# A change to a kernel

A Trainium2 kernel in raw Bass. Each change is traced through the code before it is run; then its result is given, and at the end why.

## The inputs

From the reference program:

~~~python
kernel_name = 'mk_flamingo_gated_d1_seqx_r2_639a69'
~~~

The reference program's inputs, by name, type and shape:

~~~text
x: float32 [2, 1024, 2048]
ctx_4096: float32 [2, 2048, 2048]
g_xattn: float32 [1]
g_ffn: float32 [1]
L0_xattn_x1_scale: float32 [1]
L0_xattn_x1_zp: float32 [1]
L0_xattn_x2_scale: float32 [1]
L0_xattn_x2_zp: float32 [1]
L0_ffn_weight: float32 [2048, 2048]
~~~

## The kernel

This version passes the check below.

~~~python
import concourse.bass as bass
from concourse import mybir
from contextlib import ExitStack
def flamingo_gated_block(nc, x, ctx, g_xattn, g_ffn, s1, z1, s2, z2, weight, out):
    f32, bf16 = mybir.dt.float32, mybir.dt.bfloat16
    i8, i16, i32 = mybir.dt.int8, mybir.dt.int16, mybir.dt.int32
    ALU, ACT, AX = mybir.AluOpType, mybir.ActivationFunctionType, mybir.AxisListType
    P = 128
    B, S, D = x.shape
    M = S // P
    K = D // P
    NC = 512
    C = D // NC
    U = C * M
    KP = 2
    PIECES = K // KP
    PW = KP * NC
    NB = 4
    WT = D // P
    TP = 3
    HELD = WT // 2
    TPC = NC // P
    EPS, FLOOR, QP = 1e-5, 1e-5, 127.0
    assert K == WT and M == 2 * NB and K * P == D and ctx.shape == (B, D, D)
    def unit(b, ffn, c, m):
        return (2 * b + ffn) * U + (c // 2) * 2 * M + (m // NB) * 2 * NB + (c % 2) * NB + m % NB
    UPPER = C * PIECES
    AGAIN = UPPER + 2 * HELD
    LATER = AGAIN + 2 * HELD
    def ctx_item(piece):
        return piece if piece < UPPER else LATER + piece - UPPER
    def turn_ln1(b, m):
        return m if b == 0 else 4 * M + m
    def turn_ln2(b, m):
        return (M + m if m < NB else 2 * M + m) if b == 0 else 5 * M + m
    def turn_w(t):
        return M + NB + t if t < HELD else 2 * M + t
    def times(n):
        return sum(1 for i in range(n % TP, n + 1, TP) if not turn_w(HELD) <= i <= turn_w(WT - 1))
    def turned(n):
        return 16 * (n // 2 + 1)
    def again_item(t, half):
        return AGAIN + 2 * (t - HELD) + half
    LN1_OPS, LN2_OPS, PEAK_OPS = 8, 7, 5
    x_t = x.rearrange("b (m p) d -> (b m) p d", p=P)
    out_t = out.rearrange("b (m p) d -> (b m) p d", p=P)
    ctx_t = ctx.rearrange("b (g p i) n -> b g p i n", p=P, i=KP)
    w_t = weight.rearrange("(t p) i -> t p i", p=P)
    es = ExitStack()
    with es:
        def sb(name, shape, dt):
            return es.enter_context(nc.sbuf_tensor(name, shape, dt))
        def sem(name):
            return es.enter_context(nc.semaphore(name))
        h = sb("h", [P, M, D], f32)
        lhs = sb("lhs", [P, M, K, P], bf16)
        q2 = sb("q2", [P, 2, K, NC], bf16)
        tw = sb("tw", [P, C, K, NC], bf16)
        w_held = tw[:, :, :, :].rearrange("p c k n -> p (c k n)").bitcast(f32)
        ring = sb("ring", [P, NB, PW], f32)
        ctx_i8 = sb("ctx_i8", [P, NB, PW], i8)
        tile_i8 = sb("tile_i8", [P, TP, D], i8)
        turned_i8 = sb("turned_i8", [P, 2, D // 2], i16)
        smalls = sb("smalls", [P, 360], f32)
        taken = [0]
        def small(*shape):
            n = shape[0] * (shape[1] if len(shape) > 1 else 1)
            taken[0] += n
            ap = smalls[:, taken[0] - n:taken[0]]
            return ap.rearrange("p (a n) -> p a n", n=shape[1]) if len(shape) > 1 else ap
        raw = small(6)
        th = small(2)
        dz = small(2)
        inv_s = small(2)
        two_inv = small(1)
        gain1 = small(1)
        gate2 = small(1)
        minus_dz = small(2)
        rest = small(2, 2)
        parts = small(3).bitcast(bf16).rearrange("p (i z) -> p i z", z=2)
        odd = small(2)
        odd_sum = small(1)
        odd_zero = small(1).bitcast(i32)
        stats = small(M, 6 * C)
        a1, b1 = small(M), small(M)
        a2, b2 = small(M), small(M)
        half_amax = small(M)
        gain2 = small(M)
        mv, ve, sd, rs, tsd = ([small(2 if i == 0 else 1) for _ in range(2)] for i in range(5))
        hr1 = small(1)
        hr2, nb2 = small(M), small(M)
        amax = small(1)
        inv_amax = small(1)
        w_part = small(2 * HELD + HELD)
        w_sum = small(1)
        w_all = small(1)
        w_mean = small(1)
        w_scale = small(1)
        gate_w = small(1)
        acc = [es.enter_context(nc.psum_tensor(f"acc{i}", [P, NC], f32)) for i in range(NB)]
        spare = es.enter_context(nc.psum_tensor("spare", [P, D], f32))
        gates_in = sem("gates_in")
        quant_in = sem("quant_in")
        x0_in = [sem(f"x0_in{c}") for c in range(C)]
        x_in = [sem(f"x_in{j}") for j in range(NB)]
        ring_in = [sem(f"ring_in{j}") for j in range(NB)]
        held_in = [sem(f"held_in{t}") for t in range(HELD)]
        ring_used = [sem(f"ring_used{j}") for j in range(NB)]
        consts = sem("consts")
        zero_parts = sem("zero_parts")
        tanh_done = sem("tanh_done")
        ctx_ready = sem("ctx_ready")
        ln1 = sem("ln1")
        ln2 = sem("ln2")
        sqrt1 = sem("sqrt1")
        sqrt2 = sem("sqrt2")
        peak = sem("peak")
        half_ln = sem("half_ln")
        i8_ready = [sem(f"i8_ready{j}") for j in range(TP)]
        turn_done = [sem(f"turn_done{j}") for j in range(2)]
        lhs_x = sem("lhs_x")
        lhs_h = sem("lhs_h")
        tw_ready = sem("tw_ready")
        held_abs = sem("held_abs")
        w_steps = sem("w_steps")
        w_all_done = sem("w_all_done")
        acc_done = sem("acc_done")
        acc_free = sem("acc_free")
        gain2_done = sem("gain2_done")
        stored = [sem(f"stored{j}") for j in range(NB)]
        block = es.enter_context(nc.Block())
        def flat(ap):
            return ap.rearrange("p a n -> p (a n)")
        def converted(n):
            for b in range(B):
                for m in range(M):
                    if n == turn_ln1(b, m):
                        return lhs_x, b * M + m + 1
                    if n == turn_ln2(b, m):
                        return lhs_h, b * M + m + 1
            return tw_ready, next(t for t in range(WT) if n == turn_w(t)) + 1
        def pairs_apart(n):
            return turned_i8[:, n % 2, :].bitcast(i8).rearrange("p (g q i) -> p g i q", q=P, i=2)
        def landed(eng, i):
            eng.wait_ge(ring_in[i % NB], 16 * (i // NB + 1))
        @block.sync
        def _(sp):
            loads = []
            def pace(landing, value, size):
                behind = 0
                for earlier, reached, its_size in reversed(loads):
                    if behind >= 2:
                        sp.wait_ge(earlier, reached)
                        break
                    behind += its_size
                loads.append((landing, value, size))
            def load_x(b, m):
                pace(x_in[m % NB], 32 * (2 * b + m // NB + (m % NB > 0)), 2)
                if m > NB:
                    sp.wait_ge(x_in[m % NB], 32 * (2 * b + 1))
                for cols in (slice(0, PW), slice(PW, D)):
                    sp.dma_start(h[:, m, cols], x_t[b * M + m][:, cols]).then_inc(x_in[m % NB], 16)
            def load_item(i, src):
                pace(ring_in[i % NB], 16 * (i // NB + 1), 1)
                if i >= NB:
                    sp.wait_ge(ring_used[i % NB], i // NB)
                place = ring[:, i % NB, :]
                sp.dma_start(place if len(src.shape) == 2 else place.rearrange("p (k n) -> p k n", k=KP),
                             src).then_inc(ring_in[i % NB], 16)
            def load_ctx(piece):
                b, c, p = piece // (C * PIECES), piece // PIECES % C, piece % PIECES
                load_item(ctx_item(piece), ctx_t[b, p, :, :, c * NC:(c + 1) * NC])
            def load_upper(first, n):
                load_item(first + n, w_t[HELD + n // 2][:, n % 2 * PW:(n % 2 + 1) * PW])
            def load_held(t):
                pace(held_in[t], 32, 2)
                for s in range(0, D, PW):
                    sp.dma_start(w_held[:, t * D + s:t * D + s + PW], w_t[t][:, s:s + PW]).then_inc(held_in[t], 16)
            def store(b, pair, m):
                cols = slice(pair * 2 * NC, (pair + 1) * 2 * NC)
                sp.wait_ge(acc_free, NB + 1 + unit(b, 1, 2 * pair + 1, m))
                sp.dma_start(out_t[b * M + m][:, cols], h[:, m, cols]).then_inc(stored[m % NB], 16)
            for c in range(C):
                sp.dma_start(h[:, 0, c * NC:(c + 1) * NC], x_t[0][:, c * NC:(c + 1) * NC]).then_inc(x0_in[c], 16)
            for n, v in enumerate((g_xattn, g_ffn)):
                sp.dma_start(raw[:, n:n + 1], v.rearrange("(a n) -> a n", a=1).to_broadcast([P, 1])).then_inc(gates_in, 16)
            def load_pieces(first, end):
                for piece in range(first, end):
                    load_ctx(piece)
            load_pieces(0, 2)
            load_x(0, 1)
            load_pieces(2, 4)
            load_x(0, 2)
            load_pieces(4, 7)
            load_x(0, 3)
            load_pieces(7, 12)
            load_x(0, 4)
            load_pieces(12, 16)
            for m in range(NB + 1, M):
                load_x(0, m)
            load_pieces(16, 20)
            for t in (0, 1, 2):
                load_held(t)
            load_pieces(20, 24)
            for t in (3, 4):
                load_held(t)
            load_pieces(24, 28)
            for t in (5, 6):
                load_held(t)
            load_pieces(28, 32)
            load_held(7)
            for n in range(2 * HELD):
                load_upper(UPPER, n)
            for n in range(NB):
                load_upper(AGAIN, n)
            for j in range(NB):
                for n in range(3):
                    load_upper(AGAIN, NB + 3 * j + n)
                store(0, 0, j)
            load_pieces(UPPER, UPPER + 2 * PIECES)
            for j in range(NB):
                store(0, 0, NB + j)
            for half in range(2):
                for j in range(NB + 1):
                    m = half * NB + j
                    if j < NB:
                        store(0, 1, m)
                    if j:
                        sp.wait_ge(stored[j - 1], 16 * (3 + half))
                        load_x(1, m - 1)
            load_pieces(UPPER + 2 * PIECES, UPPER + 4 * PIECES)
            with sp.Fori(0, 2) as pair:
                with sp.Fori(0, 2) as half:
                    for j in range(NB):
                        sp.wait_ge(acc_free, pair * (2 * M) + half * (2 * NB) + (NB + 1 + unit(1, 1, 1, j)))
                        cols = bass.ds(pair * (2 * NC), 2 * NC)
                        sp.dma_start(out_t[bass.ds(half * NB + (M + j), 1), :, cols].rearrange("o p d -> p (o d)"),
                                     flat(h[:, bass.ds(half * NB + j, 1), cols])).then_inc(stored[j], 16)
            for j in range(NB):
                sp.wait_ge(stored[j], 16 * B * 4)
        @block.gpsimd
        def _(pool):
            def quant(n, tile, scale, offset):
                if n >= TP:
                    pool.wait_ge(turn_done[(n - TP) % 2], turned(n - TP))
                nc.gpsimd.tensor_scalar(tile_i8[:, n % TP, :], tile, scale, offset,
                                        ALU.mult, ALU.add).then_inc(i8_ready[n % TP], 1)
            def quant1(b, m):
                pool.wait_ge(ln1, (b * M + m + 1) * LN1_OPS)
                quant(turn_ln1(b, m), h[:, m, :], a1[:, m:m + 1], b1[:, m:m + 1])
            def quant2(b, m):
                pool.wait_ge(peak, (b * M + m + 1) * PEAK_OPS)
                quant(turn_ln2(b, m), h[:, m, :], a2[:, m:m + 1], b2[:, m:m + 1])
            def ctx_quant(piece):
                i = ctx_item(piece)
                landed(pool, i)
                pool.wait_ge(ctx_ready, piece - (NB - 1))
                nc.gpsimd.tensor_scalar(ctx_i8[:, piece % NB, :], ring[:, i % NB, :], inv_s[:, 1:2], dz[:, 1:2],
                                        ALU.mult, ALU.add).then_inc(ring_used[i % NB], 1)
            def held_quant(t):
                quant(turn_w(t), w_held[:, t * D:(t + 1) * D], w_scale[:, 0:1], 0.0)
            def again_quant(t):
                n = turn_w(t)
                pool.wait_ge(turn_done[(n - TP) % 2], turned(n - TP))
                for half in range(2):
                    i = again_item(t, half)
                    landed(pool, i)
                    nc.gpsimd.tensor_scalar(tile_i8[:, n % TP, half * PW:(half + 1) * PW], ring[:, i % NB, :],
                                            w_scale[:, 0:1], 0.0, ALU.mult, ALU.add).then_inc(ring_used[i % NB], 1)
            def step(count, ins):
                count[0] += 1
                ins.then_inc(zero_parts, 1)
                pool.wait_ge(zero_parts, count[0])
            pool.wait_ge(consts, 1)
            G, n = nc.gpsimd, [0]
            step(n, G.tensor_scalar(minus_dz[:, :], dz[:, :], -1.0, 0.0, ALU.mult, ALU.add))
            step(n, G.tensor_copy(parts[:, 0, :], minus_dz[:, :]))
            step(n, G.tensor_tensor(rest[:, 0, :], minus_dz[:, :], parts[:, 0, :], ALU.subtract))
            step(n, G.tensor_copy(parts[:, 1, :], rest[:, 0, :]))
            step(n, G.tensor_tensor(rest[:, 1, :], rest[:, 0, :], parts[:, 1, :], ALU.subtract))
            step(n, G.tensor_copy(parts[:, 2, :], rest[:, 1, :]))
            step(n, G.tensor_tensor(odd[:, :], dz[:, :], dz[:, :], ALU.mult))
            step(n, G.tensor_tensor(odd_sum[:, :], odd[:, 0:1], odd[:, 1:2], ALU.add))
            step(n, G.tensor_scalar(odd_zero[:, :], odd_sum[:, :], 0.0, None, ALU.is_gt))
            for m in range(NB):
                quant1(0, m)
            for piece in range(PIECES, 2 * PIECES):
                ctx_quant(piece)
            for m in range(NB, M):
                quant1(0, m)
            for piece in range(2 * PIECES, 4 * PIECES):
                ctx_quant(piece)
            for m in range(NB - 1):
                quant2(0, m)
            pool.wait_ge(w_steps, 1)
            nc.gpsimd.partition_all_reduce(w_all[:, :], w_sum[:, :], P, bass.bass_isa.ReduceOp.add).then_inc(w_all_done, 1)
            quant2(0, NB - 1)
            pool.wait_ge(w_steps, 3)
            for t in range(1, HELD, 2):
                held_quant(t)
            for m in range(NB, M):
                quant2(0, m)
            for t in range(HELD + 1, WT, 2):
                again_quant(t)
            for piece in range(4 * PIECES, 6 * PIECES):
                ctx_quant(piece)
            for m in range(M):
                quant1(1, m)
            for piece in range(6 * PIECES, 8 * PIECES):
                ctx_quant(piece)
            for m in range(M):
                quant2(1, m)
        @block.scalar
        def _(act):
            for n, v in enumerate((z1, z2, s1, s2)):
                act.dma_start(raw[:, 2 + n:3 + n], v.rearrange("(a n) -> a n", a=1).to_broadcast([P, 1])).then_inc(quant_in, 16)
            act.wait_ge(gates_in, 2 * 16)
            nc.scalar.activation(th[:, :], raw[:, 0:2], ACT.Tanh).then_inc(tanh_done, 1)
            def ctx_quant(piece):
                i = ctx_item(piece)
                landed(act, i)
                if piece >= NB:
                    act.wait_ge(ctx_ready, piece - (NB - 1))
                nc.scalar.activation(ctx_i8[:, piece % NB, :], ring[:, i % NB, :], ACT.Identity,
                                     bias=dz[:, 1:2], scale=inv_s[:, 1:2]).then_inc(ring_used[i % NB], 1)
            def ctx_bf(piece):
                i, chunk, p = ctx_item(piece), piece // PIECES, piece % PIECES
                act.wait_ge(ring_used[i % NB], i // NB + 1)
                if chunk >= 2:
                    act.wait_ge(acc_done, unit((chunk - 2) // C, 0, (chunk - 2) % C, M - 1) + 1)
                nc.scalar.activation(flat(q2[:, chunk % 2, p * KP:(p + 1) * KP, :]), ctx_i8[:, piece % NB, :],
                                     ACT.Copy).then_inc(ctx_ready, 1)
            def ctx_pieces(first, end):
                ctx_quant(first)
                for piece in range(first, end):
                    if piece + 1 < end:
                        ctx_quant(piece + 1)
                    ctx_bf(piece)
            def ctx_chunk(chunk):
                for p in range(PIECES):
                    ctx_bf(chunk * PIECES + p)
            def deviation1(b, m):
                act.wait_ge(ln1, (b * M + m) * LN1_OPS + 3)
                nc.scalar.activation(sd[0][:, :], ve[0][:, :], ACT.Sqrt).then_inc(sqrt1, 1)
            def deviation2(b, m):
                act.wait_ge(ln2, (b * M + m) * LN2_OPS + 3)
                nc.scalar.activation(sd[1][:, :], ve[1][:, :], ACT.Sqrt).then_inc(sqrt2, 1)
            def halve(b, m):
                t = b * M + m
                act.wait_ge(ln2, (t + 1) * LN2_OPS)
                if t:
                    act.wait_ge(peak, (t - 1) * PEAK_OPS + 1)
                else:
                    act.wait_ge(held_abs, HELD)
                nc.scalar.activation(spare[:, :], h[:, m, :], ACT.Identity,
                                     bias=nb2[:, m:m + 1], scale=hr2[:, m:m + 1]).then_inc(half_ln, 1)
            def turn(n):
                if n >= 2:
                    act.wait_ge(*converted(n - 2))
                act.dma_start_transpose(turned_i8[:, n % 2, :].rearrange("p (g q) -> p g q", q=P),
                                        tile_i8[:, n % TP, :].bitcast(i16)).then_inc(turn_done[n % 2], 16)
            def turn_whole(n):
                act.wait_ge(i8_ready[n % TP], times(n))
                turn(n)
            def turn1(b, m):
                turn_whole(turn_ln1(b, m))
            def turn2(b, m):
                turn_whole(turn_ln2(b, m))
            def ln_h_bf(b, m):
                n = turn_ln2(b, m)
                act.wait_ge(turn_done[n % 2], turned(n))
                act.wait_ge(acc_done, unit(b, 0, C - 1, m) + 1)
                nc.scalar.activation(lhs[:, m, :, :].rearrange("p (g i) q -> p g i q", i=2), pairs_apart(n),
                                     ACT.Copy).then_inc(lhs_h, 1)
            def turn_weight(t):
                if t < HELD:
                    turn_whole(turn_w(t))
                else:
                    for half in range(2):
                        i = again_item(t, half)
                        act.wait_ge(ring_used[i % NB], i // NB + 1)
                    turn(turn_w(t))
            def upper_sum(*halves):
                for n in halves:
                    i = UPPER + n
                    landed(act, i)
                    place = ring[:, i % NB, :]
                    nc.scalar.activation(place, place, ACT.Abs, accum_out=w_part[:, n:n + 1]).then_inc(ring_used[i % NB], 1)
            def held_sum(t):
                act.wait_ge(held_in[t], 32)
                if t:
                    act.wait_ge(held_abs, t)
                nc.scalar.activation(spare[:, :], w_held[:, t * D:(t + 1) * D], ACT.Abs,
                                     accum_out=w_part[:, 2 * HELD + t:2 * HELD + t + 1]).then_inc(held_abs, 1)
            def held_quant(t):
                n = turn_w(t)
                act.wait_ge(turn_done[(n - TP) % 2], turned(n - TP))
                act.wait_ge(w_steps, 3)
                nc.scalar.activation(tile_i8[:, n % TP, :], w_held[:, t * D:(t + 1) * D], ACT.Identity,
                                     scale=w_scale[:, 0:1]).then_inc(i8_ready[n % TP], 1)
            def again_quant(t):
                n = turn_w(t)
                act.wait_ge(turn_done[(n - TP) % 2], turned(n - TP))
                for half in range(2):
                    i = again_item(t, half)
                    landed(act, i)
                    nc.scalar.activation(tile_i8[:, n % TP, half * PW:(half + 1) * PW], ring[:, i % NB, :], ACT.Identity,
                                         scale=w_scale[:, 0:1]).then_inc(ring_used[i % NB], 1)
            deviation1(0, 0)
            ctx_pieces(0, 2)
            turn1(0, 0)
            deviation1(0, 1)
            ctx_pieces(2, 4)
            turn1(0, 1)
            deviation1(0, 2)
            ctx_pieces(4, 7)
            turn1(0, 2)
            deviation1(0, 3)
            ctx_pieces(7, 8)
            turn1(0, 3)
            for piece in range(8, 14):
                ctx_bf(piece)
            deviation1(0, 4)
            for piece in range(14, 16):
                ctx_bf(piece)
            for m in range(NB + 1, M):
                deviation1(0, m)
                turn1(0, m - 1)
            turn1(0, M - 1)
            for t in (0, 1, 2):
                held_sum(t)
            ctx_chunk(2)
            for t in (3, 4):
                held_sum(t)
            ctx_chunk(3)
            for t in (5, 6, 7):
                held_sum(t)
            for m in range(NB):
                upper_sum(4 * m)
                deviation2(0, m)
                upper_sum(4 * m + 1)
                upper_sum(4 * m + 2)
                halve(0, m)
                if m >= 1:
                    turn2(0, m - 1)
                upper_sum(4 * m + 3)
                if m >= 2:
                    ln_h_bf(0, m - 2)
            held_quant(0)
            turn2(0, 3)
            ln_h_bf(0, 2)
            turn_weight(0)
            deviation2(0, 4)
            ln_h_bf(0, 3)
            halve(0, 4)
            turn_weight(1)
            held_quant(2)
            deviation2(0, 5)
            turn_weight(2)
            turn_weight(3)
            halve(0, 5)
            held_quant(4)
            deviation2(0, 6)
            turn_weight(4)
            turn_weight(5)
            halve(0, 6)
            held_quant(6)
            deviation2(0, 7)
            turn_weight(6)
            turn_weight(7)
            halve(0, 7)
            turn2(0, 4)
            turn2(0, 5)
            ln_h_bf(0, 4)
            turn2(0, 6)
            ln_h_bf(0, 5)
            again_quant(8)
            turn2(0, 7)
            ln_h_bf(0, 6)
            turn_weight(8)
            ln_h_bf(0, 7)
            turn_weight(9)
            for t in range(HELD + 2, WT, 2):
                again_quant(t)
                turn_weight(t)
                turn_weight(t + 1)
            ctx_chunk(4)
            ctx_chunk(5)
            for half in range(2):
                for j in range(NB):
                    m = half * NB + j
                    deviation1(1, m)
                    if j:
                        turn1(1, m - 1)
                turn1(1, m)
            ctx_chunk(6)
            ctx_chunk(7)
            for half in range(2):
                for j in range(NB):
                    m = half * NB + j
                    deviation2(1, m)
                    halve(1, m)
                    if j >= 1:
                        turn2(1, m - 1)
                    if j >= 2:
                        ln_h_bf(1, m - 2)
                turn2(1, m)
                ln_h_bf(1, m - 1)
                ln_h_bf(1, m)
        @block.tensor
        def _(pe):
            pe.wait_ge(zero_parts, 9)
            other_zero = pe.value_load(odd_zero[0:1, 0:1], min_val=0, max_val=1)
            def zero_point_terms(bank, m, cc):
                with pe.Fori(0, K) as k:
                    mk = lhs[:, bass.ds(m, 1), bass.ds(k, 1), :].rearrange("p a b n -> p (a b n)")
                    ck = q2[:, bass.ds(cc, 1), bass.ds(k, 1), :].rearrange("p a b n -> p (a b n)")
                    ones = [[parts[:, i, z:z + 1] for i in range(3)] for z in range(2)]
                    for i in range(3):
                        nc.tensor.matmul(bank, ones[0][i].to_broadcast([P, P]), ck, start=False, stop=False)
                        nc.tensor.matmul(bank, mk, ones[1][i].to_broadcast([P, NC]), start=False, stop=False)
                        for o in range(3):
                            nc.tensor.matmul(bank, ones[0][i].to_broadcast([P, P]), ones[1][o].to_broadcast([P, NC]),
                                             start=False, stop=False)
            for b in range(B):
                with pe.Fori(0, 2) as pair, pe.Fori(0, 2) as half, pe.Fori(0, 2) as cc:
                    for j in range(NB):
                        m = half * NB + j
                        pe.wait_ge(lhs_x, half * NB + (b * M + j + 1))
                        pe.wait_ge(acc_free, pair * (2 * M) + half * (2 * NB) + cc * NB + (unit(b, 0, 0, j) + 1))
                        for k in range(K):
                            if j == 0 and k % KP == 0:
                                pe.wait_ge(ctx_ready, pair * (2 * PIECES) + cc * PIECES + (b * C * PIECES + k // KP + 1))
                            if k == K - 1:
                                with pe.If(other_zero != 0):
                                    zero_point_terms(acc[j][:, :], m, cc)
                            done = nc.tensor.matmul(acc[j][:, :], flat(lhs[:, bass.ds(m, 1), k, :]), flat(q2[:, bass.ds(cc, 1), k, :]),
                                                    start=(k == 0), stop=(k == K - 1))
                        done.then_inc(acc_done, 1)
                with pe.Fori(0, 2) as pair, pe.Fori(0, 2) as half, pe.Fori(0, 2) as cc:
                    for j in range(NB):
                        m = half * NB + j
                        if b == 0 and j == 0:
                            pe.wait_ge(tw_ready, pair * (2 * TPC) + cc * TPC + TPC)
                        pe.wait_ge(lhs_h, half * NB + (b * M + j + 1))
                        pe.wait_ge(acc_free, pair * (2 * M) + half * (2 * NB) + cc * NB + (unit(b, 1, 0, j) + 1))
                        for k in range(K):
                            done = nc.tensor.matmul(acc[j][:, :], flat(lhs[:, bass.ds(m, 1), k, :]),
                                                    flat(tw[:, bass.ds(pair * 2 + cc, 1), k, :]),
                                                    start=(k == 0), stop=(k == K - 1))
                        done.then_inc(acc_done, 1)
        @block.vector
        def _(dve):
            V = nc.vector
            def step(count, s, ins):
                count[0] += 1
                ins.then_inc(s, 1)
                dve.wait_ge(s, count[0])
            V.memset(gate_w[:, :], 0.0).then_inc(acc_free, NB)
            dve.wait_ge(quant_in, 4 * 16)
            n_const = [0]
            step(n_const, consts, V.tensor_scalar(dz[:, :], raw[:, 2:4], -128.0, None, ALU.add))
            step(n_const, consts, V.reciprocal(inv_s[:, :], raw[:, 4:6]))
            step(n_const, consts, V.tensor_scalar(two_inv[:, :], inv_s[:, 0:1], 2.0, None, ALU.mult))
            def gains():
                dve.wait_ge(tanh_done, 1)
                n = n_const
                step(n, consts, V.tensor_scalar(gain1[:, :], th[:, 0:1], raw[:, 4:5], raw[:, 5:6], ALU.mult, ALU.mult))
                step(n, consts, V.tensor_scalar(gate2[:, :], th[:, 1:2], 2.0 / QP, None, ALU.mult))
            def half_rstd(n, s, i, out, done, count):
                dve.wait_ge(done, count)
                step(n, s, V.reciprocal(rs[i][:, :], sd[i][:, :]))
                step(n, s, V.scalar_tensor_tensor(out=tsd[i][:, :], in0=rs[i][:, :], scalar=ve[i][:, 0:1],
                                                  in1=sd[i][:, :], op0=ALU.mult, op1=ALU.add))
                step(n, s, V.reciprocal(out, tsd[i][:, :]))
            def ln_x_var(b, m):
                if b or m:
                    dve.wait_ge(x_in[m % NB], 32 * (2 * b + m // NB + (1 if m % NB else 0)))
                n = [(b * M + m) * LN1_OPS]
                for c in range(C):
                    if b == m == 0:
                        dve.wait_ge(x0_in[c], 16)
                    last = V.bn_stats(stats[:, m, 6 * c:6 * c + 6], h[:, m, c * NC:(c + 1) * NC])
                step(n, ln1, last)
                step(n, ln1, V.bn_aggr(mv[0][:, :], stats[:, m, :]))
                step(n, ln1, V.tensor_scalar(ve[0][:, :], mv[0][:, 1:2], EPS, None, ALU.add))
            def ln_x_scale(b, m):
                n = [(b * M + m) * LN1_OPS + 3]
                half_rstd(n, ln1, 0, hr1[:, :], sqrt1, b * M + m + 1)
                step(n, ln1, V.tensor_scalar(a1[:, m:m + 1], hr1[:, :], two_inv[:, 0:1], None, ALU.mult))
                step(n, ln1, V.scalar_tensor_tensor(out=b1[:, m:m + 1], in0=mv[0][:, 0:1], scalar=a1[:, m:m + 1], in1=dz[:, 0:1],
                                                    op0=ALU.mult, op1=ALU.subtract, reverse1=True))
            def ln_h_var(b, m):
                n = [(b * M + m) * LN2_OPS + 1]
                dve.wait_ge(ln2, n[0])
                step(n, ln2, V.bn_aggr(mv[1][:, :], stats[:, m, :]))
                step(n, ln2, V.tensor_scalar(ve[1][:, :], mv[1][:, 1:2], EPS, None, ALU.add))
            def ln_h_scale(b, m):
                n = [(b * M + m) * LN2_OPS + 3]
                half_rstd(n, ln2, 1, hr2[:, m:m + 1], sqrt2, b * M + m + 1)
                step(n, ln2, V.tensor_scalar(nb2[:, m:m + 1], mv[1][:, 0:1], hr2[:, m:m + 1], -1.0, ALU.mult, ALU.mult))
            def ln_h_peak(b, m):
                t = b * M + m
                n = [t * PEAK_OPS]
                dve.wait_ge(half_ln, t + 1)
                step(n, peak, V.tensor_reduce(amax[:, :], spare[:, :], AX.X, ALU.max, apply_absolute_value=True))
                step(n, peak, V.tensor_scalar(half_amax[:, m:m + 1], amax[:, :], FLOOR / 2, None, ALU.max))
                step(n, peak, V.reciprocal(inv_amax[:, :], half_amax[:, m:m + 1]))
                step(n, peak, V.tensor_scalar(a2[:, m:m + 1], hr2[:, m:m + 1], inv_amax[:, 0:1], QP, ALU.mult, ALU.mult))
                step(n, peak, V.tensor_scalar(b2[:, m:m + 1], nb2[:, m:m + 1], inv_amax[:, 0:1], QP, ALU.mult, ALU.mult))
            def ln_x_bf(b, m):
                n = turn_ln1(b, m)
                dve.wait_ge(turn_done[n % 2], turned(n))
                V.tensor_copy(lhs[:, m, :, :].rearrange("p (g i) q -> p g i q", i=2), pairs_apart(n)).then_inc(lhs_x, 1)
            def weight_bf(t):
                c = t // TPC
                if t % TPC == 0:
                    for n in (turn_w(2 * c), turn_w(2 * c + 1)):
                        dve.wait_ge(i8_ready[n % TP], times(n))
                n = turn_w(t)
                dve.wait_ge(turn_done[n % 2], turned(n))
                V.tensor_scalar(tw[:, c, :, t % TPC * P:(t % TPC + 1) * P].rearrange("p (g i) q -> p g i q", i=2),
                                pairs_apart(n), 1.0, -1.0, ALU.min, ALU.max).then_inc(tw_ready, 1)
            def add_xattn(b, c, m):
                u = unit(b, 0, c, m)
                hc = h[:, m, c * NC:(c + 1) * NC]
                dve.wait_ge(acc_done, u + 1)
                V.scalar_tensor_tensor(out=hc, in0=acc[m % NB][:, :], scalar=gain1[:, 0:1], in1=hc,
                                       op0=ALU.mult, op1=ALU.add).then_inc(acc_free, 1)
                dve.wait_ge(acc_free, u + NB + 1)
                last = V.bn_stats(stats[:, m, 6 * c:6 * c + 6], hc)
                if c == C - 1:
                    last.then_inc(ln2, 1)
            def add_ffn(b, c, m, u=None):
                if u is None:
                    u, hc, gain = unit(b, 1, c, m), h[:, m, c * NC:(c + 1) * NC], gain2[:, m:m + 1]
                    bank = acc[m % NB]
                    if c == 0:
                        V.tensor_scalar(gain, half_amax[:, m:m + 1], gate_w[:, 0:1], None, ALU.mult).then_inc(gain2_done, 1)
                        dve.wait_ge(gain2_done, b * M + m + 1)
                dve.wait_ge(acc_done, u + 1)
                V.scalar_tensor_tensor(out=hc, in0=bank[:, :], scalar=gain, in1=hc,
                                       op0=ALU.mult, op1=ALU.add).then_inc(acc_free, 1)
            def weight_scale():
                dve.wait_ge(held_abs, HELD)
                for j in range(NB):
                    dve.wait_ge(ring_used[j], AGAIN // NB)
                n = [0]
                step(n, w_steps, V.tensor_reduce(w_sum[:, :], w_part[:, :], AX.X, ALU.add))
                dve.wait_ge(w_all_done, 1)
                step(n, w_steps, V.tensor_scalar(w_mean[:, :], w_all[:, :], 1.0 / (D * D), EPS, ALU.mult, ALU.max))
                step(n, w_steps, V.reciprocal(w_scale[:, :], w_mean[:, :]))
                step(n, w_steps, V.tensor_scalar(gate_w[:, :], w_mean[:, :], gate2[:, 0:1], None, ALU.mult))
            A, Z = range(NB), range(NB, M)
            def second_pair(b):
                for half in (A, Z):
                    for m in half:
                        add_xattn(b, 2, m)
                        if m == NB:
                            if b == 0:
                                weight_scale()
                            ln_h_peak(b, m - 1)
                    for m in half:
                        add_xattn(b, 3, m)
                        ln_h_var(b, m)
                        if m % NB:
                            ln_h_peak(b, m - 1)
                        ln_h_scale(b, m)
                        if b == 0 and m >= NB:
                            weight_bf(2 * (m - NB))
                            weight_bf(2 * (m - NB) + 1)
                ln_h_peak(b, M - 1)
            def ln_x(b, m):
                ln_x_var(b, m)
                ln_x_scale(b, m)
            for m in A:
                ln_x(0, m)
                if m == 0:
                    gains()
                else:
                    ln_x_bf(0, m - 1)
            add_xattn(0, 0, 0)
            ln_x_bf(0, NB - 1)
            ln_x(0, 4)
            add_xattn(0, 0, 1)
            add_xattn(0, 0, 2)
            ln_x(0, 5)
            add_xattn(0, 0, 3)
            ln_x_bf(0, 4)
            ln_x(0, 6)
            add_xattn(0, 1, 0)
            ln_x_bf(0, 5)
            ln_x(0, 7)
            add_xattn(0, 1, 1)
            ln_x_bf(0, 6)
            add_xattn(0, 1, 2)
            ln_x_bf(0, 7)
            add_xattn(0, 1, 3)
            for c in (0, 1):
                for m in Z:
                    add_xattn(0, c, m)
            second_pair(0)
            for m in A:
                add_ffn(0, 0, m)
            for m in A:
                add_ffn(0, 1, m)
                weight_bf(HELD + m)
            for m in Z:
                add_ffn(0, 0, m)
                weight_bf(HELD + m)
            for m in Z:
                add_ffn(0, 1, m)
            for c in (2, 3):
                for m in A:
                    add_ffn(0, c, m)
            for m in Z:
                add_ffn(0, 2, m)
                ln_x(1, m - NB)
                if m >= NB + 2:
                    ln_x_bf(1, m - NB - 2)
            for m in Z:
                add_ffn(0, 3, m)
                if m < NB + 2:
                    ln_x_bf(1, m - NB + 2)
            for m in A[:NB - 1]:
                add_xattn(1, 0, m)
            ln_x_var(1, NB)
            add_xattn(1, 0, NB - 1)
            ln_x_scale(1, NB)
            ln_x_var(1, NB + 1)
            add_xattn(1, 1, 0)
            ln_x_scale(1, NB + 1)
            ln_x_var(1, NB + 2)
            add_xattn(1, 1, 1)
            ln_x_scale(1, NB + 2)
            ln_x_bf(1, NB)
            ln_x_var(1, NB + 3)
            add_xattn(1, 1, 2)
            ln_x_scale(1, NB + 3)
            ln_x_bf(1, NB + 1)
            add_xattn(1, 1, 3)
            ln_x_bf(1, NB + 2)
            add_xattn(1, 0, NB)
            ln_x_bf(1, NB + 3)
            for m in Z[1:]:
                add_xattn(1, 0, m)
            for m in Z:
                add_xattn(1, 1, m)
            second_pair(1)
            for half in (A, Z):
                for c in (0, 1):
                    for m in half:
                        add_ffn(1, c, m)
            for half in (A, Z):
                for c in (2, 3):
                    for m in half:
                        add_ffn(1, c, m)
_INS = ["x", "ctx_4096", "g_xattn", "g_ffn", "L0_xattn_x1_scale", "L0_xattn_x1_zp", "L0_xattn_x2_scale",
        "L0_xattn_x2_zp", "L0_ffn_weight"]
def kernel(**inputs):
    import numpy as np
    import concourse.bacc as bacc
    from concourse.bass_utils import run_bass_kernel_spmd
    nc = bacc.Bacc("TRN2", target_bir_lowering=False, num_devices=1, dynamic_dma_scratch_size=64)
    arrays, args = {}, []
    for name in _INS:
        a = np.ascontiguousarray(inputs[name])
        arrays[f"in_{name}"] = a
        args.append(nc.dram_tensor(f"in_{name}", a.shape, mybir.dt.from_np(a.dtype), kind="ExternalInput").ap())
    shape = np.asarray(inputs["x"]).shape
    out = nc.dram_tensor("out", shape, mybir.dt.float32, kind="ExternalOutput").ap()
    flamingo_gated_block(nc, args[0], args[1], args[2], args[3], args[4], args[5], args[6], args[7], args[8], out)
    return run_bass_kernel_spmd(nc, [arrays], core_ids=[0]).results[0]["out"]
~~~

## The check

Each version is built for the chip and then run in the instruction-level simulator with its race detector on. The run must end, and the outputs must be finite and agree with the reference within bounds. A version can fail by a data race, a semaphore race, a deadlock, NaN or inf, wrong values, a read of memory that it has not written, or a refusal by the build. The simulator fills memory that was never written with NaN and refuses most reads of bytes that still belong to an earlier tile.

## Change 1, to the kernel above

~~~diff
--- before.py
+++ after.py
@@ -143,6 +143,17 @@
             return turned_i8[:, n % 2, :].bitcast(i8).rearrange("p (g q i) -> p g i q", q=P, i=2)
         def landed(eng, i):
             eng.wait_ge(ring_in[i % NB], 16 * (i // NB + 1))
+        def turn(eng, n):
+            if turn_w(HELD) <= n <= turn_w(WT - 1):
+                for half in range(2):
+                    i = again_item(n - turn_w(0) - NB, half)
+                    eng.wait_ge(ring_used[i % NB], i // NB + 1)
+            else:
+                eng.wait_ge(i8_ready[n % TP], times(n))
+            if n >= 2:
+                eng.wait_ge(*converted(n - 2))
+            eng.dma_start_transpose(turned_i8[:, n % 2, :].rearrange("p (g q) -> p g q", q=P),
+                                    tile_i8[:, n % TP, :].bitcast(i16)).then_inc(turn_done[n % 2], 16)
         @block.sync
         def _(sp):
             loads = []
@@ -199,12 +210,9 @@
             for m in range(NB + 1, M):
                 load_x(0, m)
             load_pieces(16, 20)
-            for t in (0, 1, 2):
+            for t in range(5):
                 load_held(t)
-            load_pieces(20, 24)
-            for t in (3, 4):
-                load_held(t)
-            load_pieces(24, 28)
+            load_pieces(20, 28)
             for t in (5, 6):
                 load_held(t)
             load_pieces(28, 32)
@@ -213,10 +221,18 @@
                 load_upper(UPPER, n)
             for n in range(NB):
                 load_upper(AGAIN, n)
-            for j in range(NB):
-                for n in range(3):
-                    load_upper(AGAIN, NB + 3 * j + n)
-                store(0, 0, j)
+            turn(sp, turn_ln2(0, NB - 1))
+            for t in range(HELD):
+                turn(sp, turn_w(t))
+            for m in range(NB, M):
+                turn(sp, turn_ln2(0, m))
+            for t in range(HELD, WT):
+                if t + 2 < WT:
+                    for half in range(2):
+                        load_upper(AGAIN, 2 * (t + 2 - HELD) + half)
+                turn(sp, turn_w(t))
+                if t % 2:
+                    store(0, 0, t // 2 - NB)
             load_pieces(UPPER, UPPER + 2 * PIECES)
             for j in range(NB):
                 store(0, 0, NB + j)
@@ -354,32 +370,12 @@
                     act.wait_ge(held_abs, HELD)
                 nc.scalar.activation(spare[:, :], h[:, m, :], ACT.Identity,
                                      bias=nb2[:, m:m + 1], scale=hr2[:, m:m + 1]).then_inc(half_ln, 1)
-            def turn(n):
-                if n >= 2:
-                    act.wait_ge(*converted(n - 2))
-                act.dma_start_transpose(turned_i8[:, n % 2, :].rearrange("p (g q) -> p g q", q=P),
-                                        tile_i8[:, n % TP, :].bitcast(i16)).then_inc(turn_done[n % 2], 16)
-            def turn_whole(n):
-                act.wait_ge(i8_ready[n % TP], times(n))
-                turn(n)
-            def turn1(b, m):
-                turn_whole(turn_ln1(b, m))
-            def turn2(b, m):
-                turn_whole(turn_ln2(b, m))
             def ln_h_bf(b, m):
                 n = turn_ln2(b, m)
                 act.wait_ge(turn_done[n % 2], turned(n))
                 act.wait_ge(acc_done, unit(b, 0, C - 1, m) + 1)
                 nc.scalar.activation(lhs[:, m, :, :].rearrange("p (g i) q -> p g i q", i=2), pairs_apart(n),
                                      ACT.Copy).then_inc(lhs_h, 1)
-            def turn_weight(t):
-                if t < HELD:
-                    turn_whole(turn_w(t))
-                else:
-                    for half in range(2):
-                        i = again_item(t, half)
-                        act.wait_ge(ring_used[i % NB], i // NB + 1)
-                    turn(turn_w(t))
             def upper_sum(*halves):
                 for n in halves:
                     i = UPPER + n
@@ -408,16 +404,16 @@
                                          scale=w_scale[:, 0:1]).then_inc(ring_used[i % NB], 1)
             deviation1(0, 0)
             ctx_pieces(0, 2)
-            turn1(0, 0)
+            turn(act, turn_ln1(0, 0))
             deviation1(0, 1)
             ctx_pieces(2, 4)
-            turn1(0, 1)
+            turn(act, turn_ln1(0, 1))
             deviation1(0, 2)
             ctx_pieces(4, 7)
-            turn1(0, 2)
+            turn(act, turn_ln1(0, 2))
             deviation1(0, 3)
             ctx_pieces(7, 8)
-            turn1(0, 3)
+            turn(act, turn_ln1(0, 3))
             for piece in range(8, 14):
                 ctx_bf(piece)
             deviation1(0, 4)
@@ -425,8 +421,8 @@
                 ctx_bf(piece)
             for m in range(NB + 1, M):
                 deviation1(0, m)
-                turn1(0, m - 1)
-            turn1(0, M - 1)
+                turn(act, turn_ln1(0, m - 1))
+            turn(act, turn_ln1(0, M - 1))
             for t in (0, 1, 2):
                 held_sum(t)
             ctx_chunk(2)
@@ -442,48 +438,23 @@
                 upper_sum(4 * m + 2)
                 halve(0, m)
                 if m >= 1:
-                    turn2(0, m - 1)
+                    turn(act, turn_ln2(0, m - 1))
                 upper_sum(4 * m + 3)
                 if m >= 2:
                     ln_h_bf(0, m - 2)
             held_quant(0)
-            turn2(0, 3)
             ln_h_bf(0, 2)
-            turn_weight(0)
-            deviation2(0, 4)
+            held_quant(2)
             ln_h_bf(0, 3)
-            halve(0, 4)
-            turn_weight(1)
-            held_quant(2)
-            deviation2(0, 5)
-            turn_weight(2)
-            turn_weight(3)
-            halve(0, 5)
-            held_quant(4)
-            deviation2(0, 6)
-            turn_weight(4)
-            turn_weight(5)
-            halve(0, 6)
-            held_quant(6)
-            deviation2(0, 7)
-            turn_weight(6)
-            turn_weight(7)
-            halve(0, 7)
-            turn2(0, 4)
-            turn2(0, 5)
-            ln_h_bf(0, 4)
-            turn2(0, 6)
-            ln_h_bf(0, 5)
-            again_quant(8)
-            turn2(0, 7)
-            ln_h_bf(0, 6)
-            turn_weight(8)
-            ln_h_bf(0, 7)
-            turn_weight(9)
-            for t in range(HELD + 2, WT, 2):
+            for m in range(NB, M):
+                deviation2(0, m)
+                halve(0, m)
+                if m < M - 2:
+                    held_quant(2 * (m - NB) + 4)
+            for m in range(NB, M):
+                ln_h_bf(0, m)
+            for t in range(HELD, WT, 2):
                 again_quant(t)
-                turn_weight(t)
-                turn_weight(t + 1)
             ctx_chunk(4)
             ctx_chunk(5)
             for half in range(2):
@@ -491,8 +462,8 @@
                     m = half * NB + j
                     deviation1(1, m)
                     if j:
-                        turn1(1, m - 1)
-                turn1(1, m)
+                        turn(act, turn_ln1(1, m - 1))
+                turn(act, turn_ln1(1, m))
             ctx_chunk(6)
             ctx_chunk(7)
             for half in range(2):
@@ -501,10 +472,10 @@
                     deviation2(1, m)
                     halve(1, m)
                     if j >= 1:
-                        turn2(1, m - 1)
+                        turn(act, turn_ln2(1, m - 1))
                     if j >= 2:
                         ln_h_bf(1, m - 2)
-                turn2(1, m)
+                turn(act, turn_ln2(1, m))
                 ln_h_bf(1, m - 1)
                 ln_h_bf(1, m)
         @block.tensor
@@ -660,16 +631,21 @@
                             if b == 0:
                                 weight_scale()
                             ln_h_peak(b, m - 1)
+                        if b == 0 and m >= NB + 2:
+                            weight_bf(m - NB - 2)
                     for m in half:
                         add_xattn(b, 3, m)
                         ln_h_var(b, m)
                         if m % NB:
                             ln_h_peak(b, m - 1)
+                        if b == 0 and m >= NB:
+                            weight_bf(m - NB + 2)
                         ln_h_scale(b, m)
-                        if b == 0 and m >= NB:
-                            weight_bf(2 * (m - NB))
-                            weight_bf(2 * (m - NB) + 1)
+                if b == 0:
+                    weight_bf(HELD - 2)
                 ln_h_peak(b, M - 1)
+                if b == 0:
+                    weight_bf(HELD - 1)
             def ln_x(b, m):
                 ln_x_var(b, m)
                 ln_x_scale(b, m)
~~~

### Trace

1. The diff, in order.
   - `turn(eng, n)` is now shared. It touches `tile_i8`, `turned_i8`, `turn_done`, `i8_ready`, `ring_used` and `again_item`.
   - The sync queue loads held tiles 0 to 4 before pieces 20 to 27.
   - The sync queue issues turns 11 to 31, mixed with the `AGAIN` loads and `store(0, 0, j)`.
   - The scalar block loses its own turn helpers, and those turns in batch 0. `held_quant`, `deviation2`, `halve`, `ln_h_bf` and `again_quant` close up.
   - The vector block moves `weight_bf(0..7)` inside `second_pair(0)`.

2. Constants. The assertions and the load lists fit D=2048: K=16, M=8, C=4, PIECES=8, HELD=8, UPPER=32, AGAIN=48, LATER=64. `turn_ln2(0,3)`=11, `turn_w(0..7)`=12..19, `turn_ln2(0,4..7)`=20..23, `turn_w(8..15)`=24..31. The sync queue issues exactly 11..31 in that order. In the helper, n=24 gives 24-12-4=8 and items 48, 49; n=31 gives t=15 and items 62, 63. The index is right.

3. Do the held loads stall the ring? `load_held(t)` needs only `pace`, whose targets are earlier loads. Scalar does `held_sum(0..2)`, then chunk 2. Piece 27 reuses the slot of piece 23, which Pool quantizes once `ctx_ready` is 20. Scalar reaches that inside chunk 2, before it needs held tile 3. No cycle forms.

4. Hand-over at n=10 (scalar) and n=11 (sync). Could the two queues disturb one counter or buffer? Turn 10 uses `turned_i8` half 0 and `turn_done[0]`; turn 11 uses half 1 and `turn_done[1]`. Turn 11 waits `converted(9)`, `lhs_h`>=2, so turn 9 landed and was read. Turn 12 waits `converted(10)`, `lhs_h`>=3, whose conversion waited for `turned(10)`. Each counter has one transfer outstanding. Tile slots are 1, 2 and 0, distinct.

5. Are transposes 10 and 11 kept apart as streams? The Trainium skill, on DMA, warns that transposes issued from SP and from ACT that are in flight together silently corrupt each other, and asks for a wait on the full completion. Turn 11 has no direct wait on turn 10. Its source needs `quant2(0, 3)`, which needs `ln_h_peak(0, 3)`, after `weight_scale`. That waits for the last `upper_sum`, issued on scalar after turn 10, then for a Pool all-reduce. A whole 2048-wide quantization follows. Nothing formally demands that turn 10 has landed, but the time between is long. The memory operands are disjoint, so this is no address race. It remains a hardware hazard with little chance of overlap here.

6. The way back: turn 32 on scalar waits `converted(30)`, not turn 31's completion. Its data comes from `quant1(1, 0)`, after Pool's ctx pieces 32 to 47, whose loads the sync queue issues only after turn 31. The gap is again long. Buffer halves are 0 and 1, and `converted(30)` protects half 0.

7. Does the scalar queue block on sync turns? `held_quant(0)` (n=12) waits turn 9. `ln_h_bf(0,2)` waits turn 10. `held_quant(2)` (n=14) waits turn 11, which needs Pool and `lhs_h`>=2, both available. `ln_h_bf(0,3)` then makes `lhs_h`=4, which turn 13 needs. `held_quant(4)` (n=16) waits turn 13; `held_quant(6)` (n=18) waits turn 15.

8. Vector, run against that. After `add_xattn(0,2,6)` comes `weight_bf(0)`: turn 12 needs `held_quant(0)` and `lhs_h`=3. `weight_bf(1)`: turn 13. `weight_bf(2)` stands before `ln_h_scale(4)`: turn 14 needs `held_quant(2)`, issued before `deviation2(0,4)`, and conversion 0. Good. `weight_bf(3)`: turn 15 needs Pool tile 3 after turn 12, and conversion 1.

9. Middle trips. `ln_h_peak(4)` needs `halve(4)`, which follows scale 4, already done. `weight_bf(4)`: turn 16 needs `held_quant(4)`, after `halve(4)` on scalar, and conversion 2. `ln_h_peak(6)` needs `halve(6)`; before it stands `held_quant(6)`, waiting turn 15, which needs conversion 1. `weight_bf(5)`, `(6)`, `(7)` need turns 17, 18, 19 and conversions 3, 4, 5, all earlier in vector order. The question of a vector-scalar cycle closes.

10. `tw` aliases `w_held`: one 16 KiB chunk c covers held tiles 2c and 2c+1. Earlier placement of `weight_bf(0)` still has waits for turns 12 and 13's `i8_ready`; `weight_bf(4)` waits for those of 14 and 15. For n=14, `times` counts 2, 5, 8, 11, 14, so 5. Tiles 4 to 7 are guarded the same way at t=8 and t=12.

11. Turns 20..23: Pool's quant of n waits turn n-3. Turn 20 needs `weight_bf(6)`, turn 21 `weight_bf(7)`, turns 22 and 23 need `ln_h_bf(0,4)` and `(0,5)`, in scalar order. Turn 24 needs `lhs_h`=7 and items 48, 49.

12. Sync ring loop. t=8 loads items 52, 53, needing 48, 49 used by `again_quant(8)`, which waits turn 21, already issued. t=9 loads 54, 55 after Pool used 50, 51, needing turn 22. t=11 loads 58, 59, needing `again_quant(11)` and turn 24. t=13 loads the last pair, 62, 63, needing `again_quant(13)` and turn 26. Sixteen items in all.

13. Could a store block a needed turn? After turn 25, `store(0, 0, 0)` waits 4+1+36=41, reached by `add_ffn(0,1,0)`, which stands before `weight_bf(8)` on vector. Turn 27 needs `weight_bf(9)`, after `add_ffn(0,1,1)`; store 1 waits for that same add. Turn 31 needs `weight_bf(13)`; store 3 waits for `add_ffn(0,1,3)`, earlier. The matmuls for these adds need only `tw_ready`=8. The order of stores per row is kept, so `stored` counts stay 3 and 4.

14. Scratch: `spare` is rewritten by `halve(m)` only after the reduce of peak m-1. `sd[1]` and `ve[1]` are rewritten only after scale m-1. Legality: the transpose on sync is HWDGE, 2-byte (`bitcast(i16)`) and into SBUF, as the skill's DMA page requires.

15. Forecast: every new wait has a producer ahead of it, and each buffer reuse has its wait. The riskiest new access is turn 11 on the sync queue beside turn 10 on scalar; `converted(9)` and the separate halves close it for memory, while stream exclusivity rests on timing only. A pass is expected.

Verdict before the run: it passes the check (chance of passing: 84 in 100).

### Result

The version failed with a data race.

~~~text
RaceCondition: Serialization hazard (transpose DMA then transpose DMA): the earlier instruction completes at semaphore $139 >= 96 and engine SP has only waited for $139 >= 80 when the current instruction issues; two descriptor streams (different issuing engines or SWDGE queues) may have crossbar transposes in flight at the same time. On trn2 both complete with status ok while whole source rows can land in the wrong columns of both destinations. Make that engine wait for the value the earlier instruction completes at, its full completion count: a smaller count, or waiting only until the earlier instruction has issued, is not enough.
Earlier instruction:
I-1182 : ACT DmaTransposeAnt wait:S[lhs_h]>=1 out=[dt.int16@turned_i8_set:[[2048, 128], [128, 8], [1, 128]]] in=[dt.int16@tile_i8_set+1024:[[3072, 128], [1, 1024]]] tile_src_rows=16 tile_src_cols=128  update:S[turn_done0]+=16
Current instruction:
I-257 :  SP DmaTransposeAnt wait:S[lhs_h]>=2 out=[dt.int16@turned_i8_set+1024:[[2048, 128], [128, 8], [1, 128]]] in=[dt.int16@tile_i8_set+2048:[[3072, 128], [1, 1024]]] tile_src_rows=16 tile_src_cols=128  update:S[turn_done1]+=16
~~~

## Trying a fix

Step 5 found this fault: ACT's I-1182 is turn 10, complete at `turn_done0` = 96; SP's I-257 is turn 11, whose `lhs_h`>=2 vouches only for 80. Step 6's return, turn 32 after 31, lacks the same wait, so both are mended in `turn`.

~~~diff
--- before.py
+++ after.py
@@ -153,4 +153,6 @@
             if n >= 2:
                 eng.wait_ge(*converted(n - 2))
+            if n in (turn_ln2(0, NB - 1), turn_ln1(1, 0)):
+                eng.wait_ge(turn_done[(n - 1) % 2], turned(n - 1))
             eng.dma_start_transpose(turned_i8[:, n % 2, :].rearrange("p (g q) -> p g q", q=P),
                                     tile_i8[:, n % TP, :].bitcast(i16)).then_inc(turn_done[n % 2], 16)
~~~

Turn 11 now waits for `turn_done[0]` >= 96 and turn 32 for `turn_done[1]` >= 256, the full counts of turns 10 and 31. Both transposes are issued ahead of what their waiters depend on, so no cycle forms, and the next increment of either counter follows its wait. Turns 9 and 30 are covered by `converted`. The remaining risk is a second fault hidden in the reordered queues; the recount of `ring_used` and `i8_ready` shows none. Chance of passing: 88 in 100.

The patched version passed the check.

The run confirms that the check accepts the patch, which was not run on a chip. It cures the fault: turn 11 now follows turn 10's landing, and only that overlap is given up. "lacks the same wait" is true of a direct wait, but turn 32 already follows turn 31's completion through vector and Pool, so that half adds no order. The wait could also stand in the sync block before `turn(sp, turn_ln2(0, NB - 1))`.

## Why change 1 failed

The deciding rule is stated by the Trainium skill's DMA page and by the message: the later stream's first transpose must wait for the earlier stream's full completion count. The data path through `peak`, `w_steps` and `i8_ready` proves only that the earlier transpose was issued.

The missing order can also harm a chip: the page records that the two can silently corrupt each other when they are in flight together. How often they would overlap here was not run. In the passing kernel every transpose was issued from ACT, so only one stream existed.

The trace in hindsight. Step 5 reached the exact pair and the rule, wrote "Nothing formally demands that turn 10 has landed", and then dismissed it because "the time between is long". The rule asks for a completion wait, whatever the delay. Comparing what `converted(9)` reaches back to on `turn_done[0]` with `turned(10)` would have shown the fault before the run. "The memory operands are disjoint" does not answer this hazard either.

Step 6 left the way back resting on time as well, but the printed code does order it. `weight_bf(15)` waits for `turned(31)`=256 on the vector queue before `ln_x(1, 0)`. Then `ln1` gates Pool's `quant1(1, 0)`, whose `i8_ready` increment gates turn 32 on ACT. A version without the patch's wait before turn 32 was not run.

Step 15 repeated the mistake by calling a pass expected while stream exclusivity "rests on timing only".

To carry over. When a kernel has more than one stream of DMA transposes (those issued from SP, those issued from ACT, or gathers with transpose from GpSimd on one queue), find at each hand-over a wait, direct or through a chain, for the earlier stream's full completion count. A long delay, disjoint buffers or proof of issue does not replace it.
